# A change to a kernel

A Trainium2 kernel in raw Bass. Each change is traced through the code before it is run; then its result is given, and at the end why.

## The inputs

The reference program's inputs, by name, type and shape:

~~~text
x: float32 [12500, 256]
src: int32 [200000]
dst: int32 [200000]
L0_gnn_W: float32 [256, 512]
L0_gnn_b: float32 [256]
L0_ffn_router_w: float32 [8, 256]
L0_ffn_w1: float32 [8, 256, 256]
L0_ffn_b1: float32 [8, 256]
L0_ffn_w2: float32 [8, 256, 256]
L0_ffn_b2: float32 [8, 256]
~~~

## The kernel

This version passes the check below. Parts that the changes do not touch are left out, as marked.

~~~python
import concourse.bass as bass
from concourse import mybir
from concourse.alu_op_type import AluOpType as ALU
from contextlib import ExitStack
P = 128
N = 12500
D = 256
E = 8
EDGES = 200000
T = (N + P - 1) // P
TAIL = N - (T - 1) * P
NP = T * P
CH = 125
NCH = EDGES // CH
GC = 32
NG = NCH // GC
BITS = 7
EXP0 = 16
POW0 = 4 * 6 + 1
KEPT = 70
LATE = 4
ND = NG // 2
LAG = 2
IB = ND - LAG
PA = ND + 1
KP, KR = 100, 4
H1, H2 = 4, 25
TP = H1 * H2
assert TP >= T
KEY = 16384
B = 7
NB = T // B
G = E * (E - 1) // 2
NT = (N + G * (P - 1)) // P
AHEAD = 4
NW = (NT + AHEAD - 1) // AHEAD
EBITS = 3
ROW = D + 4
PADID = NP - 1
DEPTH = 8
BLK = 9
PAIRS = T // 2
LBANK = [2, 3, 6, 7]
TBANK = [0, 1, 4, 5]
PBANK = [4, 5, 0, 1, 6, 7]
RG = 28
ROUTED = [(n, min(RG, T - n)) for n in range(0, T, RG)]
PIECES = [(n, B) for n in range(0, T - B, B)] + [(91, 4), (95, 3)]
TURNED = [(n, t, min(2, first + more - t)) for n, (first, more) in enumerate(PIECES) for t in range(first, first + more, 2)]
OB = 7
SCALE = 64.0
EPS = 1e-5
def gathered(n):
    return 16 * sum(PIECES[k][1] for k in range(n % 2, n + 1, 2))
def turned(t):
    return sum(at < t for _, at, _ in TURNED)
class Count:
    def __init__(self, eng, sem):
        self.eng, self.sem, self.base, self.n = eng, sem, 0, 0
    def start(self, base):
        self.base, self.n = base, 0
    def done(self, instruction):
        instruction.then_inc(self.sem, 1)
        self.n += 1
    def settle(self):
        self.eng.wait_ge(self.sem, self.base + self.n)
def gnn_moe(nc, x, src_cols, edge_rows, wg, bg, rw, w1, b1, w2, b2, out):
    f32, f16, bf16, i32, u16, u8 = (mybir.dt.float32, mybir.dt.float16, mybir.dt.bfloat16, mybir.dt.int32, mybir.dt.uint16,
                               mybir.dt.uint8)
    ACT = mybir.ActivationFunctionType
    AX = mybir.AxisListType
    ds = bass.ds
    SIZE = {f32: 4, i32: 4, f16: 2, bf16: 2, u16: 2}
    agg_rows = nc.dram_tensor("agg_rows", [NP + P, D], f32).ap()
    tok_rows = nc.dram_tensor("tok_rows", [NP, ROW], f32).ap()
    key_rows = nc.dram_tensor("key_rows", [NCH, 2 * CH], i32).ap()
    ctx = ExitStack()
    with ctx:
        def sb(name, shape, dt):
            return ctx.enter_context(nc.sbuf_tensor(name, shape, dt))
        def sem(name):
            return ctx.enter_context(nc.semaphore(name))
        big = sb("big", [P, T * D * 4], u8)
        w1s = [[sb(f"w1s{w}{c}", [P, E, D], f16) for c in range(2)] for w in range(2)]
        w2s = [[sb(f"w2s{w}{c}", [P, E, D], f16) for c in range(2)] for w in range(2)]
        wgs = sb("wgs", [P, 2, 2, 2 * D], f16)
        rws = sb("rws", [P, 2, E], f32)
        b1s = sb("b1s", [P, E, 2], f32)
# ... lines 89 to 126 left out
        arena_bytes = 70656
        arena = sb("arena", [P, arena_bytes], u8)
        class Arena:
            def __init__(self, base, size):
                self.at, self.base, self.size = 0, base, size
            def take(self, shape, dt):
                n = SIZE[dt]
                for s in shape[1:]:
                    n *= s
                a = self.base[0:shape[0], self.at:self.at + n].bitcast(dt)
                self.at += (n + 31) // 32 * 32
                assert self.at <= self.size, self.at
                names = "abcdef"[:len(shape) - 1]
                if len(names) > 1:
                    a = a.rearrange(f"p ({' '.join(names)}) -> p {' '.join(names)}",
                                    **{k: s for k, s in zip(names, shape[1:])})
                return a
        xs = Arena(big, T * D * 4).take([P, T, D], f32)
        one = Arena(arena, arena_bytes)
        lo7 = one.take([CH, NCH], bf16)
        hi1 = one.take([CH, NCH], bf16)
        hi2 = one.take([CH, NCH], bf16)
        prep = Arena(arena, arena_bytes)
        prep.at = one.at
        src_rows = prep.take([P, NCH], i32)
        srcs = src_rows[0:CH, :]
        part = prep.take([CH, NCH], i32)
        quot = prep.take([CH, NCH], i32)
        oh_lo = one.take([CH, GC, P, 2], bf16)
        oh_hi = one.take([CH, GC, TP, 2], bf16)
        oh_1 = one.take([CH, GC, H1, 2], bf16)
        oh_2 = one.take([CH, GC, H2, 2], bf16)
        weigh = one.take([CH, GC, H1, 2], bf16)
        iota = one.take([P, P, 2], bf16)
        xn = one.take([P, 2, 2, D], f32)
        xh = one.take([P, 2, 2 * D], f16)
        xl = one.take([P, 2, 2 * D], f16)
        pb = one.take([P, 2, 2 * D], f32)
        wst = one.take([P, 2, 2 * D], f32)
        wgf = wst.rearrange("p k d -> p (k d)")
        onesh = one.take([P, P], f16)
        brow = one.take([P, D], f16)
        bpart = xn[0:1, 0, :, :].rearrange("p a d -> p (a d)").bitcast(f16)[:, 0:3 * D].rearrange("p (n d) -> p n d", d=D)
        brest = pb[0:1, 0, 0:D]
        late = Arena(big, T * D * 4)
        late.at = KEPT * D * 4
        vbuf = late.take([P, NG, T], f32)
        two = Arena(arena, arena_bytes)
        t32 = Arena(arena, arena_bytes).take([P, 2, B, D], f32)
        er = two.take([P, 2, B, 2 * CH], i32)
        found = two.take([P, B, CH], f32)
        wm = two.take([P, B], f32)
        wmi = two.take([P, B], i32)
        wabs = two.take([P, B], f32)
        pg = two.take([P, 2, B, D], f32)
# ... lines 182 to 199 left out
        base = three.take([64, T], bf16)
# ... lines 201 to 225 left out
        bank = [ctx.enter_context(nc.psum_tensor(f"bank{i}", [P, 512], f32)) for i in range(8)]
# ... lines 227 to 231 left out
        w_prep = sem("w_prep")
        zeroed, iota_ready, consts_ready = sem("zeroed"), sem("iota_ready"), sem("consts_ready")
        pool_done, vec_done, act_done = sem("pool_done"), sem("vec_done"), sem("act_done")
        self_taken = sem("self_taken")
        std_ready, ln_ready, var_ready = sem("std_ready"), sem("ln_ready"), sem("var_ready")
        onehots_ready, onehots_used = sem("onehots_ready"), sem("onehots_used")
        xn_ready, xt_ready, xh_ready, xl_ready = sem("xn_ready"), sem("xt_ready"), sem("xh_ready"), sem("xl_ready")
        rest_ready, w_high = sem("rest_ready"), sem("w_high")
        g_ready, self_added, agg_copied = sem("g_ready"), sem("self_added"), sem("agg_copied")
        brow_zeroed, bparts_ready, s_brows = sem("brow_zeroed"), sem("bparts_ready"), sem("s_brows")
        agg_stored = [sem("agg_stored0"), sem("agg_stored1")]
        s_brow = sem("s_brow")
        cid_ready, scaled = sem("cid_ready"), sem("scaled")
        quot_ready, hi1_ready, linear_high = sem("quot_ready"), sem("hi1_ready"), sem("linear_high")
        er_full = [sem("er_full0"), sem("er_full1")]
        er_used, gat_ready = sem("er_used"), sem("gat_ready")
        consts3_ready = sem("consts3_ready")
        s_b2, b2_scaled = sem("s_b2"), sem("b2_scaled")
        pg_full = [sem("pg_full0"), sem("pg_full1")]
        pg_used = sem("pg_used")
        t_ready, tt_ready, ttc_ready, lg_ready = sem("t_ready"), sem("tt_ready"), sem("ttc_ready"), sem("lg_ready")
        ttl_ready, rw_ready = sem("ttl_ready"), sem("rw_ready")
        rows_stored = [sem("rows_stored0"), sem("rows_stored1")]
# ... lines 255 to 273 left out
        def key_part(rows, q):
            return rows[q * KP * KR:(q + 1) * KP * KR, :].rearrange("(p r) c -> p (r c)", r=KR)
        def tokens(a, t, n):
            return a[ds(t * P, n * P), :].rearrange("(s p) d -> p s d", p=P)
        def tile(i, u, d):
            return i + (u + d) // DEPTH, (u + d) % DEPTH
        def wait_tile(eng, semaphore, i, u, more):
            count = i * DEPTH + (u + more)
            if not isinstance(count, int) or count > 0:
                eng.wait_ge(semaphore, count)
# ... lines 284 to 303 left out
        def word(eng, k):
            return eng.value_load(tab[0:1, ds(k, 1)])
        def load_experts(eng, known, i, u):
            k = u // AHEAD
            if u % AHEAD == 0 and u < NT:
                known[k] = word(eng, i * (DEPTH // AHEAD) + k)
        def experts_of(known, u):
            codes = known[u // AHEAD] >> (2 * EBITS * (u % AHEAD))
            return [codes & (E - 1), (codes >> EBITS) & (E - 1)]
        @block.sync
        def _(sp):
            def load_x(c):
                sp.dma_start(xs[:, c * x_chunk:(c + 1) * x_chunk, :], tokens(x, c * x_chunk, x_chunk)).then_inc(s_x[c], 16)
            def load_late(c):
                first = KEPT + c * LATE
                n = min(LATE, T - 1 - first)
                sp.dma_start(xs[:, first:first + n, :], tokens(x, first, n)).then_inc(s_late[c], 16)
                if first + n == T - 1:
                    sp.dma_start(xs[0:TAIL, T - 1, :], x[(T - 1) * P:N, :]).then_inc(s_late[c], 16)
            sp.dma_start(src_rows, src_cols).then_inc(s_src, 16)
            sp.wait_ge(s_src, 16)
            sp.dma_start(bgs[:, :], bg.rearrange("(a d) -> a d", a=1).broadcast_to([P, D])).then_inc(s_small, 16)
            load_x(0)
            sp.dma_start(wgf, wg).then_inc(s_wg, 16)
# ... lines 328 to 340 left out
            def load_weight(w, e, k):
                sp.dma_start(wst[:, k, :].rearrange("p (c f) -> p c f", c=2),
                             w[ds(e, 1), :, :].rearrange("e (c k) f -> k (e c) f", k=P)).then_inc(s_wst[k], 16)
            def store_agg(i, k):
                sp.wait_ge(agg_copied, i + 1)
                sp.dma_start(agg_rows[ds(2 * i * P, 2 * P), :].rearrange("(k p) d -> p k d", p=P),
                             pb[:, k, :].rearrange("p (k d) -> p k d", k=2)).then_inc(agg_stored[k], 16)
            def store_and_load(i, k, w, e):
                store_agg(i, k)
                sp.wait_ge(w_prep, i - IB)
                load_weight(w, e, k)
# ... lines 352 to 376 left out
            sp.dma_start(b2t.rearrange("p e d -> p (e d)"),
                         b2.rearrange("(a e) d -> a (e d)", a=1).broadcast_to([P, E * D])).then_inc(s_b2, 16)
            for n, (first, more) in enumerate(PIECES):
                sp.wait_ge(t_ready, first + more)
                sp.dma_start(tok_rows[first * P:(first + more) * P, 0:D].rearrange("(s p) d -> p s d", p=P),
                             t32[:, n % 2, 0:more, :]).then_inc(rows_stored[n % 2], 16)
            sp.wait_ge(meta_ready, 1)
            sp.dma_start(tok_rows[:, D:ROW].rearrange("(t p) m -> p t m", p=P), meta[:, :, :]).then_inc(meta_stored, 16)
            for k in range(DEPTH):
                sp.wait_ge(out_stored[k], 16 * len(range(k, NT, DEPTH)))
        @block.gpsimd
        def _(pool):
            did = Count(pool, pool_done)
            gp = nc.gpsimd
            gp.iota(iota, [[1, P], [0, 2]], 0, 0, allow_small_or_imprecise_dtypes=True).then_inc(iota_ready, 1)
            gp.memset(brow, 0.0).then_inc(brow_zeroed, 1)
            for j in range(GC):
                gp.memset(weigh.rearrange("p (g c) h q -> p g c h q", g=2)[:, :, j // 2, :, j % 2],
                          2.0 ** (BITS * j + EXP0 - 127)).then_inc(iota_ready, 1)
            gp.memset(onesh, 1.0).then_inc(consts_ready, 1)
            did.done(gp.iota(pow2[:, :].bitcast(f32), [[4, NG]], POW0, 0, allow_small_or_imprecise_dtypes=True))
            gp.memset(eps[:, :], EPS).then_inc(iota_ready, 1)
            did.done(gp.memset(minus1[:, :], -1.0))
            gp.iota(nid[:, :], [[P, T]], 0, 1, allow_small_or_imprecise_dtypes=True).then_inc(consts_ready, 1)
            did.done(gp.memset(ident[:, :], 0.0))
            did.done(gp.memset(identh[:, :], 0.0))
            did.done(gp.memset(nidenth[:, :], 0.0))
            did.done(gp.memset(idents[:, :], 0.0))
            did.settle()
            gp.tensor_scalar(pow2[:, :], pow2[:, :].bitcast(f32), float(1 << 23), None, ALU.mult).then_inc(consts_ready, 1)
            for m, v in ((ident, 1.0), (identh, 1.0), (nidenth, -1.0), (idents, SCALE)):
                gp.affine_select(out=m[:, :], in_=m[:, :], compare_op=ALU.not_equal, fill=v, base=0,
                                 pattern=[[-1, P]], channel_multiplier=1).then_inc(consts_ready, 1)
            gp.iota(kcode, [[KEY, CH]], KEY, 0).then_inc(consts3_ready, 1)
            def early_norm(p, k):
                of = ds(2 * p, 2)
# ... lines 413 to 421 left out
                did.settle()
                gp.tensor_tensor(nmr[:, of], negm[:, k, :], rstd[:, of], ALU.mult).then_inc(ln_ready, 1)
            did.done(gp.memset(tri, 1.0))
            gp.memset(ones, 1.0).then_inc(consts3_ready, 1)
            did.done(gp.memset(qr[:, :], 1.0))
            did.settle()
            gp.memset(qr[0:32, :], float(P)).then_inc(consts3_ready, 1)
            gp.iota(iota2[:, :, :], [[1, P], [0, 2]], 0, 0, allow_small_or_imprecise_dtypes=True).then_inc(consts3_ready, 1)
            gp.iota(tval[:, :], [[1, T]], 0, 0, allow_small_or_imprecise_dtypes=True).then_inc(consts3_ready, 1)
            did.done(gp.memset(identg[:, :, :], 0.0))
            gp.iota(jrow[:, :], [[1, NT]], 0, 0, allow_small_or_imprecise_dtypes=True).then_inc(consts3_ready, 1)
            gp.iota(pone[:, :], [[1, 1]], 1, 1, allow_small_or_imprecise_dtypes=True).then_inc(consts3_ready, 1)
            did.done(gp.memset(steps[:, 0:1], 0.0))
            did.done(gp.memset(steps[:, 1:2], 1.0))
            gp.iota(rank, [[-1, E]], E, 0, allow_small_or_imprecise_dtypes=True).then_inc(consts3_ready, 1)
            did.settle()
            gp.affine_select(out=tri, in_=tri, compare_op=ALU.is_gt, fill=0.0, base=0,
                             pattern=[[1, P]], channel_multiplier=-1).then_inc(consts3_ready, 1)
            early_norm(0, 0)
            pool.wait_ge(linear_high, 2)
            pool.wait_ge(s_small, 48)
            did.done(gp.tensor_scalar(brest, bgs[0:1, 0:D], SCALE, None, ALU.mult))
# ... lines 444 to 489 left out
            for n, (first, more) in enumerate(PIECES):
                pool.wait_ge(gat_ready, (first + more - 1) // B + 1)
                if n >= 2:
                    pool.wait_ge(pg_used, n - 1)
# ... lines 494 to 497 left out
            def gather_tile(j):
                gp.indirect_dma_start(xg[:, j % DEPTH, :], None, tok_rows,
                                      bass.IndirectOffsetOnAxis(gidx[:, j:j + 1], 0)).then_inc(xg_full[j % DEPTH], 16)
# ... lines 501 to 513 left out
        def _(act):
            sc = nc.scalar
            def take_groups(d):
                act.wait_ge(onehots_used, 2 * d + 2)
                sums = bank[4][:, 0:2 * TP].bitcast(u16).rearrange("p (g t h) -> p g t h", g=2, h=2)
                for h in range(2):
                    g = 2 * d + h
                    last = sc.activation(vbuf[:, ds(g, 1), :].rearrange("p a t -> p (a t)"), sums[:, h, 0:T, 1], ACT.Copy,
                                         scale=pow2[:, ds(g, 1)].bitcast(f32))
                last.then_inc(scaled, 1)
# ... lines 524 to 526 left out
            def row(t):
                return xs[:, ds(t, 1), :].rearrange("p a d -> p (a d)")
            def sums(p, k):
                for h in range(2):
                    last = sc.activation(junk[h], row(2 * p + h), ACT.Identity, accum_out=sumb[:, k, h:h + 1])
                return last
            def means(k):
                adid.done(sc.activation(negm[:, k, :], sumb[:, k, :], ACT.Copy, scale=-1.0 / D))
            def squares(p, k):
                for h in range(2):
                    last = sc.activation(junk[2 + h], row(2 * p + h), ACT.Square, bias=negm[:, k, h:h + 1],
                                         accum_out=sqb[:, k, h:h + 1])
                return last
            def root(k):
                sc.activation(stdb[:, k, :], sqb[:, k, :], ACT.Sqrt, bias=eps[:, :], scale=1.0 / D).then_inc(std_ready, 1)
            def deviation(p, k):
                act.wait_ge(var_ready, p - PA + 1)
                sc.activation(stdb[:, k, :], mvb[:, k, :, 1], ACT.Sqrt, bias=eps[:, :]).then_inc(std_ready, 1)
            def take_self(i, k):
                sc.activation(xs[:, ds(2 * i, 2), :].rearrange("p a d -> p (a d)"), bank[2 + k][:, :], ACT.Copy,
                              scale=1.0 / SCALE).then_inc(self_taken, 1)
            def normalise(i, k):
                for h in range(2):
                    t = 2 * i + h
                    sc.activation(xn[:, k, h, :], xs[:, ds(t, 1), :].rearrange("p a d -> p (a d)"), ACT.Identity,
                                  bias=nmr[:, ds(t, 1)], scale=rstd[:, ds(t, 1)]).then_inc(xn_ready, 1)
            def take_high(i, k, first):
                act.wait_ge(xt_ready, i + 1)
                if not first:
                    act.wait_ge(g_ready, i - 1)
                sc.activation(xh[:, k, :], bank[k][:, :], ACT.Copy).then_inc(xh_ready, 1)
            def take_low(i, k, first):
                act.wait_ge(rest_ready, i + 1)
                if not first:
                    act.wait_ge(g_ready, i - 1)
                sc.activation(xl[:, k, :], bank[7][:, :], ACT.Copy).then_inc(xl_ready, 1)
            def take_products(i, k, first):
                act.wait_ge(g_ready, i + 1)
                if not first:
                    act.wait_ge(agg_stored[k], 8 * (i - k))
                sc.activation(pb[:, k, :], bank[5 + k][:, :], ACT.Copy, scale=1.0 / SCALE).then_inc(agg_copied, 1)
            def high_weight(m, k, ws, e):
                act.wait_ge(s_wst[k], 8 * (m - k) + 16)
                for c in range(2):
                    last = sc.activation(ws[0][c][:, ds(e, 1), :].rearrange("p e f -> p (e f)"),
                                         wst[:, k, c * D:(c + 1) * D], ACT.Copy, scale=SCALE)
                last.then_inc(w_high, 1)
            def act_pair(d, k, groups=True, ws=None, e=None):
                known = isinstance(d, int)
                i = d - LAG
                ahead = groups and (not known or d + 2 < PA)
                if ahead:
                    adid.start(before_pairs + 3 * d)
                    adid.done(sums(d + 2, k))
                if not groups and (not known or d + 1 < T // 2):
                    deviation(d + 1, 1 - k)
                if groups:
                    take_groups(d)
                if not known or 0 <= i + 1 < T // 2:
                    take_high(i + 1, 1 - k, known and i + 1 < 2)
                if ahead:
                    adid.settle()
                if not known or d < T // 2:
                    act.wait_ge(ln_ready, d + 1)
                if ahead:
                    means(k)
                    adid.settle()
                if known and d == 0:
                    act.wait_ge(s_brows, 48)
                if not known or d < T // 2:
                    normalise(d, k)
                if ahead:
                    adid.done(squares(d + 2, k))
                    adid.settle()
                    root(k)
                if not known or i >= 0:
                    take_products(i, k, known and i < 2)
                if groups and (not known or i >= 0):
                    take_self(i, k)
                if groups and (not known or i + 1 >= 0):
                    take_low(i + 1, 1 - k, known and i + 1 < 2)
                if ws is not None:
                    high_weight(d - ND, 1 - k, ws, e)
            act.wait_ge(quot_ready, 1)
            sc.activation(hi1, quot, ACT.Copy).then_inc(hi1_ready, 1)
            act.wait_ge(iota_ready, 2 + GC)
            act.wait_ge(s_x[0], 16)
            adid.done(sums(0, 0))
            adid.settle()
            means(0)
            adid.done(sums(1, 1))
            adid.settle()
            means(1)
            adid.settle()
            adid.done(squares(0, 0))
# ... lines 622 to 627 left out
            act.wait_ge(s_small, 48)
            sc.activation(bpart[:, 0, :], bgs[0:1, 0:D], ACT.Copy, scale=SCALE).then_inc(linear_high, 1)
            act.wait_ge(s_wg, 16)
            sc.activation(wgs[:, 0, :, :].rearrange("p a b -> p (a b)"), wgf, ACT.Copy, scale=SCALE).then_inc(linear_high, 1)
            act.wait_ge(consts_ready, 7)
            for d in range(4):
                act_pair(d, d % 2)
            for c in range(1, 2 * PA // x_chunk + 1):
                act.wait_ge(s_x[c], 16)
            with act.Fori(2, ND // 2) as j:
                for k in range(2):
                    act_pair(2 * j + k, k)
            act_pair(ND - 1, (ND - 1) % 2)
            for m in range(E):
                act_pair(ND + m, (ND + m) % 2, groups=False, ws=w1s, e=m)
            act.wait_ge(s_keys, 64)
            for m in range(E, 2 * E):
                act_pair(ND + m, (ND + m) % 2, groups=False, ws=w2s, e=m - E)
            for d in range(ND + 2 * E, T // 2 + LAG):
                act_pair(d, d % 2, groups=False)
            def copy_transposed(m):
                _, t, n = TURNED[m]
                act.wait_ge(tt_ready, t + n)
                if m >= 4:
                    act.wait_ge(lg_ready, m - 3)
                sc.activation(tTh[:, m % 4, 0:n * D], bank[TBANK[m % 4]][:, 0:n * D], ACT.Copy).then_inc(ttc_ready, 1)
            m = 0
            for n, (first, more) in enumerate(PIECES):
                if n == 2:
                    act.wait_ge(s_b2, 16)
                    flat = b2t.rearrange("p e d -> p (e d)")
                    sc.activation(flat, flat, ACT.Copy, scale=SCALE).then_inc(b2_scaled, 1)
                act.wait_ge(var_ready, T // 2 - PA + n + 1)
                sc.activation(std[:, first:first + more], mv[:, first:first + more, 1], ACT.Sqrt,
# ... lines 662 to 676 left out
            act.wait_ge(m2_ready, 1)
            sc.activation(e2v, m2, ACT.Exp, scale=1.0 / SCALE).then_inc(lexp_ready, 1)
            for k in range(PAIRS // OB):
                act.wait_ge(onhi_ready, k + 1)
# ... lines 681 to 687 left out
            def high_tokens(i, u):
                wait_tile(act, xd_ready, i, u, 1)
                wait_tile(act, h_ready, i, u, -3)
                sc.activation(xth[:, u % 4, :], bank[u % 2][:, 0:2 * P], ACT.Copy).then_inc(xth_ready, 1)
            def high_hidden(i, u):
                wait_tile(act, gelu_ready, i, u, 1)
                wait_tile(act, y_ready, i, u, -3)
                sc.activation(hh[:, u % 4, :], h32[:, u % 2, :], ACT.Copy).then_inc(hh_ready, 1)
            def gelu(i, u, e):
                wait_tile(act, h_ready, i, u, 1)
                wait_tile(act, hl_ready, i, u, -1)
                for x in range(2):
                    for f in range(2):
                        at = (2 * x + f) * P
                        last = sc.activation(h32[:, u % 2, at:at + P], bank[2 + u % 2][:, at:at + P], ACT.Gelu,
                                             bias=b1s[:, ds(e[x], 1), f], scale=1.0 / SCALE)
                last.then_inc(gelu_ready, 1)
            def first_bias(i, u, e):
                if not isinstance(i, int) or i > 0:
                    act.wait_ge(out_stored[u], 16 * i)
                sc.activation(ob[:, u, :], b2t[:, ds(e[0], 1), :].rearrange("p a d -> p (a d)"), ACT.Identity,
                              bias=xg[:, u, D + 1:D + 2], scale=xg[:, u, D + 2:D + 3]).then_inc(bias_ready, 1)
            def act_step(i, u, j, known):
                if j is None or 0 <= j - 1 < NT:
                    high_hidden(*tile(i, u, -1))
                if j is None or j + 2 < NT:
                    high_tokens(*tile(i, u, 2))
                if j is None or 0 <= j < NT:
                    e = experts_of(known, u if j is None else j)
                    first_bias(i, u, e)
                    gelu(i, u, e)
            schedule(act, act_step)
        @block.tensor
        def _(pe):
            mm = nc.tensor.matmul
            pe.wait_ge(consts_ready, 7)
            def groups_of_chunks(d):
                pe.wait_ge(onehots_ready, d + 1)
                if not isinstance(d, int) or d > 0:
                    pe.wait_ge(scaled, d)
                for h in range(2):
                    for c in range(GC):
                        at = (h * GC + c) // 2
                        last = mm(bank[4][:, h * TP:(h + 1) * TP], oh_lo[:, at, :, c % 2], oh_hi[:, at, :, c % 2],
                                  start=(c == 0), stop=(c == GC - 1))
                    last.then_inc(onehots_used, 1)
            def node_linear(i, k, first, early):
                pe.wait_ge(xl_ready, i + 1)
                if not first:
                    if early:
                        pe.wait_ge(self_taken, i - 1)
                    elif i >= IB + 2:
                        pe.wait_ge(self_added, i - IB - 1)
                    else:
                        pe.wait_ge(self_taken, i - 1)
                    pe.wait_ge(agg_copied, i - 1)
                for h in range(2):
                    mm(bank[5 + k][:, h * D:(h + 1) * D], onesh, brow, start=True, stop=False)
                    if early:
                        mm(bank[2 + k][:, h * D:(h + 1) * D], idents[:, :],
                           xs[:, ds(2 * i + h, 1), :].rearrange("p a d -> p (a d)"), start=True, stop=False)
                    n = 0
                    for c in range(2):
                        for a, w in ((xh, 0), (xh, 1), (xl, 0)):
                            for to, half in ((bank[2 + k], 0), (bank[5 + k], 1)):
                                last = mm(to[:, h * D:(h + 1) * D], a[:, k, h * D + c * P:h * D + (c + 1) * P],
                                          wgs[:, w, c, half * D:(half + 1) * D],
                                          start=(not early and half == 0 and n == 0), stop=(n == 5))
                            n += 1
                last.then_inc(g_ready, 1)
            def node_transposes(i, k, first):
                pe.wait_ge(xn_ready, 2 * i + 2)
                if not first:
                    pe.wait_ge(xl_ready, i - 1)
                for h in range(2):
                    for c in range(2):
                        last = mm(bank[k][:, h * D + c * P:h * D + (c + 1) * P], xn[:, k, h, c * P:(c + 1) * P],
                                  ident[:, :], start=True, stop=True)
                last.then_inc(xt_ready, 1)
            def node_rest(i, k, first=False):
                if not first:
                    pe.wait_ge(xl_ready, i)
                for h in range(2):
                    for c in range(2):
                        mm(bank[7][:, h * D + c * P:h * D + (c + 1) * P], xn[:, k, h, c * P:(c + 1) * P],
                           ident[:, :], start=(h == 0 and c == 0), stop=False)
                pe.wait_ge(xh_ready, i + 1)
                mm(bank[7][:, :], nidenth[:, :], xh[:, k, :], start=False, stop=True).then_inc(rest_ready, 1)
            def pe_pair(d, k, groups=True):
                known = isinstance(d, int)
                i = d - LAG
# ... lines 779 to 840 left out
            def count(n):
                pe.wait_ge(hot_ready, n + 1)
                first, more = ROUTED[n]
                for t in range(first, first + more):
                    last = mm(bank[2][0:G, t:t + 1], hot[:, t // 2, :, t % 2], ones[:, 0:1], start=True, stop=True)
                return last
            def places_in(n, lhs, what, k):
                first, end = blocks[n]
                return mm(bank[PBANK[n]][:, 0:(end - first) * 2 * G], lhs,
                          what[:, first:end, :, :].rearrange("p t g q -> p (t g q)"), start=(k == 0), stop=(k == 1))
# ... lines 851 to 857 left out
            pe.wait_ge(nt_ready, 1)
            mm(bank[2][0:G, 100:101], tri[0:G, 0:G], ntb[:, 0:1], start=True, stop=True).then_inc(start_ready, 1)
            pe.wait_ge(spread_ready, 1)
            for n in range(6):
# ... lines 862 to 877 left out
            def tile_in(i, u):
                wait_tile(pe, xtl_ready, i, u, -1)
                pe.wait_ge(xg_full[u], 16 * i + 16)
                for c in range(2):
                    last = nc.tensor.transpose(bank[u % 2][:, c * P:(c + 1) * P], xg[:, u, c * P:(c + 1) * P], ident[:, :])
                last.then_inc(xd_ready, 1)
# ... lines 884 to 893 left out
            def second_layer(e):
                parts = {}
                for x in range(2):
                    for w in range(2):
                        for c in range(2):
                            parts[x, w, c] = w2s[w][c][:, ds(e[x], 1), :].rearrange("p a d -> p (a d)")
                            pe.lower_ap(parts[x, w, c])
                return parts
# ... lines 902 to 914 left out
            def tile_out(i, u, parts):
                wait_tile(pe, hl_ready, i, u, 1)
                wait_tile(pe, o_ready, i, u, -1)
                for x in range(2):
                    to = bank[4 + u % 2][:, x * D:(x + 1) * D]
                    n = 0
                    for c in range(2):
                        for a, w in ((hh, 0), (hl, 0), (hh, 1)):
                            at = (2 * x + c) * P
                            last = mm(to, a[:, u % 4, at:at + P], parts[x, w, c], start=(n == 0), stop=(n == 5))
                            n += 1
                last.then_inc(y_ready, 1)
            def pe_step(i, u, j, known):
                if j is None or j + 2 < NT:
                    tile_in(*tile(i, u, 2))
                if j is None or 0 <= j < NT:
                    tile_hidden(i, u, first_layer(experts_of(known, u if j is None else j)))
                if j is None or 0 <= j - 2 < NT:
                    tile_out(*tile(i, u, -2), second_layer(experts_of(known, (u if j is None else j) - 2)))
            schedule(pe, pe_step)
        @block.vector
        def _(dve):
            ve = nc.vector
            did = Count(dve, vec_done)
            def step(instruction):
                did.done(instruction)
                did.settle()
            dve.wait_ge(s_src, 16)
            step(ve.tensor_scalar(part, srcs, 7, None, ALU.logical_shift_right))
            ve.tensor_scalar(quot, part, 1.0 / H2, -0.48, ALU.mult, ALU.add).then_inc(quot_ready, 1)
            did.done(ve.scalar_tensor_tensor(lo7, part, -float(P), srcs, ALU.mult, ALU.add))
            dve.wait_ge(quot_ready, 1)
            did.done(ve.scalar_tensor_tensor(hi2, quot, -float(H2), part, ALU.mult, ALU.add))
            def statistics(p, k):
                for h in range(2):
                    last = ve.bn_stats(bst3[:, 2 * k + h, :], xs[:, ds(2 * p + h, 1), :].rearrange("p a d -> p (a d)"))
                did.done(last)
            def variance(k):
                for h in range(2):
                    last = ve.bn_aggr(mvb[:, k, h, :], bst3[:, 2 * k + h, :])
                last.then_inc(var_ready, 1)
            def layer_norm(p, k):
                of = ds(2 * p, 2)
                dve.wait_ge(std_ready, p + 1)
                step(ve.reciprocal(rstd[:, of], stdb[:, k, :]))
                ve.scalar_tensor_tensor(nmr[:, of], mvb[:, k, :, 0], -1.0, rstd[:, of], ALU.mult, ALU.mult
                                        ).then_inc(ln_ready, 1)
            def pairs(table, d):
                return table[:, ds(2 * d * GC, 2 * GC)].rearrange("p (c q) -> p c q", q=2).unsqueeze(2)
            def low_onehots(d, h):
                of = slice(h * GC // 2, (h + 1) * GC // 2)
                ve.tensor_tensor(oh_lo[:, of, :, :], iota[0:CH, :, :].unsqueeze(1).broadcast_to([CH, GC // 2, P, 2]),
                                 lo7[:, ds((2 * d + h) * GC, GC)].rearrange("p (c q) -> p c q", q=2).unsqueeze(2)
                                 .broadcast_to([CH, GC // 2, P, 2]), ALU.is_equal)
            def first_high(d):
                did.done(ve.tensor_tensor(oh_1, iota[0:CH, 0:H1, :].unsqueeze(1).broadcast_to([CH, GC, H1, 2]),
                                          pairs(hi1, d).broadcast_to([CH, GC, H1, 2]), ALU.is_equal))
            def second_high(d):
                ve.tensor_tensor(oh_2, iota[0:CH, 0:H2, :].unsqueeze(1).broadcast_to([CH, GC, H2, 2]),
                                 pairs(hi2, d).broadcast_to([CH, GC, H2, 2]), ALU.is_equal)
            def weigh_high():
                did.done(ve.tensor_tensor(oh_1, oh_1, weigh, ALU.mult))
            def high_products():
                for a in range(H1):
                    last = ve.tensor_tensor(oh_hi[:, :, a * H2:(a + 1) * H2, :], oh_2,
                                            oh_1[:, :, a:a + 1, :].broadcast_to([CH, GC, H2, 2]), ALU.mult)
                last.then_inc(onehots_ready, 1)
            def add_self(i, k):
                dve.wait_ge(g_ready, i + 1)
                xp = xs[:, ds(2 * i, 2), :].rearrange("p a d -> p (a d)")
                ve.scalar_tensor_tensor(xp, bank[2 + k][:, :], 1.0 / SCALE, xp, ALU.mult, ALU.add
                                        ).then_inc(self_added, 1)
            def low_pair(i, k):
                dve.wait_ge(xh_ready, i + 1)
                dve.wait_ge(g_ready, i - 1)
                ve.tensor_tensor(xl[:, k, :], bank[k][:, :], xh[:, k, :], ALU.subtract).then_inc(xl_ready, 1)
            def low_weight(m, k, ws, e):
                dve.wait_ge(w_high, m + 1)
                for c in range(2):
                    high, low = (ws[n][c][:, ds(e, 1), :].rearrange("p e f -> p (e f)") for n in range(2))
                    last = ve.scalar_tensor_tensor(low, wst[:, k, c * D:(c + 1) * D], SCALE, high, ALU.mult, ALU.subtract)
                last.then_inc(w_prep, 1)
            latest = latest_found[:, :]
            def edge_step(d, k, base):
                known = isinstance(d, int)
                more = not known or d < ND - 1
                did.start(base)
                high_products()
                if more:
                    dve.wait_ge(onehots_ready, d + 1)
                    first_high(d + 1)
                    second_high(d + 1)
                if more:
                    did.settle()
                    weigh_high()
                    for h in range(2):
                        dve.wait_ge(onehots_used, 2 * d + 1 + h)
                        low_onehots(d + 1, h)
                    did.settle()
                else:
                    dve.wait_ge(scaled, ND - 1)
                    left = NG - 2
                    while left % 2 == 0:
                        left //= 2
                        step(ve.tensor_tensor(vbuf[:, 0:left, :], vbuf[:, 0:left, :], vbuf[:, left:2 * left, :], ALU.max))
                    step(ve.tensor_tensor(latest, vbuf[:, 0, :], vbuf[:, 1, :], ALU.max))
                    for g in range(2, left):
                        step(ve.tensor_tensor(latest, latest, vbuf[:, g, :], ALU.max))
            dve.wait_ge(iota_ready, 2 + GC)
            did.settle()
            second_high(0)
            dve.wait_ge(hi1_ready, 1)
            first_high(0)
            did.settle()
            weigh_high()
            for h in range(2):
                low_onehots(0, h)
            did.settle()
            per = 2
            for d in range(4):
                edge_step(d, d % 2, did.base + did.n)
            before = did.base + did.n - 4 * per
            with dve.Fori(2, ND // 2) as j:
                for k in range(2):
                    edge_step(2 * j + k, k, before + per * (2 * j + k))
            edge_step(ND - 1, (ND - 1) % 2, before + per * (ND - 1))
            for c in range(len(s_x)):
                dve.wait_ge(s_x[c], 16)
            def node_step(d):
# ... lines 1044 to 1046 left out
                if d + 1 < T // 2:
                    statistics(d + 1, (d + 1) % 2)
                    did.settle()
                    variance((d + 1) % 2)
                if ND - 1 <= d - LAG < T // 2:
                    low_pair(d - LAG, d % 2)
                if d - LAG - 1 >= IB:
# ... lines 1054 to 1060 left out
            dve.wait_ge(consts3_ready, 10)
            dve.wait_ge(scaled, ND)
            did.settle()
            for g in (NG - 2, NG - 1):
# ... lines 1065 to 1078 left out
            for b in range(NB):
# ... lines 1080 to 1093 left out
                step(ve.tensor_scalar(wmi, wmi, KEY - 1, None, ALU.bitwise_and))
                ve.tensor_tensor(gat[:, of], wmi, wabs, ALU.add).then_inc(gat_ready, 1)
                for d in steps_left[2 * b + 3:2 * b + 4]:
                    node_step(d)
            def route(c):
# ... lines 1099 to 1101 left out
                def wide(a):
                    return a[:, of].unsqueeze(2).broadcast_to([P, n, E])
# ... lines 1104 to 1126 left out
                ve.tensor_tensor(hot[:, pairs_of, :, :], iota2[:, 1:G + 1, :].unsqueeze(1).broadcast_to([P, n // 2, G, 2]),
                                 pidp[:, of].rearrange("p (t q) -> p t q", q=2).unsqueeze(2).broadcast_to([P, n // 2, G, 2]),
                                 ALU.is_equal).then_inc(hot_ready, 1)
            def low_turned(upto):
                while low_turned.done < upto:
# ... lines 1132 to 1229 left out
            def two(row, k):
                return row[:, 2 * OB * k:2 * OB * (k + 1)].rearrange("p (t q) -> p t q", q=2).unsqueeze(2)
# ... lines 1232 to 1255 left out
            def low_tokens(i, u):
                wait_tile(dve, xth_ready, i, u, 1)
                wait_tile(dve, h_ready, i, u, -3)
                ve.tensor_tensor(xtl[:, u % 4, :], bank[u % 2][:, 0:2 * P], xth[:, u % 4, :], ALU.subtract
                                 ).then_inc(xtl_ready, 1)
            def low_hidden(i, u):
                wait_tile(dve, hh_ready, i, u, 1)
                wait_tile(dve, y_ready, i, u, -3)
                ve.tensor_tensor(hl[:, u % 4, :], h32[:, u % 2, :], hh[:, u % 4, :], ALU.subtract).then_inc(hl_ready, 1)
            def second_bias(i, u, e):
                wait_tile(dve, bias_ready, i, u, 1)
                ve.scalar_tensor_tensor(ob[:, u, :], b2t[:, ds(e[1], 1), :].rearrange("p a d -> p (a d)"),
                                        xg[:, u, D + 3:D + 4], ob[:, u, :], ALU.mult, ALU.add).then_inc(biases_ready, 1)
            def residual(i, u):
                wait_tile(dve, biases_ready, i, u, 1)
                ve.scalar_tensor_tensor(ob[:, u, :], xg[:, u, 0:D], xg[:, u, D:D + 1], ob[:, u, :], ALU.mult, ALU.add
                                        ).then_inc(res_ready, 1)
            def first_expert(i, u):
                wait_tile(dve, y_ready, i, u, 1)
                wait_tile(dve, res_ready, i, u, 1)
                ve.scalar_tensor_tensor(ob[:, u, :], bank[4 + u % 2][:, 0:D], xg[:, u, D + 2:D + 3], ob[:, u, :],
                                        ALU.mult, ALU.add).then_inc(oa_ready, 1)
            def second_expert(i, u):
                wait_tile(dve, oa_ready, i, u, 1)
                ve.scalar_tensor_tensor(ob[:, u, :], bank[4 + u % 2][:, D:2 * D], xg[:, u, D + 3:D + 4], ob[:, u, :],
                                        ALU.mult, ALU.add).then_inc(o_ready, 1)
# ... lines 1282 to 1298 left out
def kernel(x, src, dst, L0_gnn_W, L0_gnn_b, L0_ffn_router_w, L0_ffn_w1, L0_ffn_b1, L0_ffn_w2, L0_ffn_b2):
# ... lines 1300 to 1319 left out
    args = [nc.dram_tensor(k, v.shape, mb.dt.from_np(v.dtype), kind="ExternalInput").ap() for k, v in arrays.items()]
    out = nc.dram_tensor("out", (N, D), mb.dt.float32, kind="ExternalOutput").ap()
# ... lines 1322 to 1324 left out
~~~

## The check

Each version is built for the chip and then run in the instruction-level simulator with its race detector on. The run must end, and the outputs must be finite and agree with the reference within bounds. A version can fail by a data race, a semaphore race, a deadlock, NaN or inf, wrong values, a read of memory that it has not written, or a refusal by the build. The simulator fills memory that was never written with NaN and refuses most reads of bytes that still belong to an earlier tile. The race detector takes semaphore waits and drains, with what follows from them, as order. Queue order serves between TensorE's matmuls and transposes, except in the row-tile case below; on another engine it does not order a compute instruction's write after an earlier compute instruction's read, whatever the distance. It also counts as data races, when nothing orders them, two engines on one PSUM bank and 32-partition quadrant, reads included; two matmuls from different row tiles of one tiling mode into one bank and quadrant; and two Pool instructions in which different Q7 cores both read or both write the same 16 partitions, the cores being counted from each operand's start partition. A wait on an engine's compute instruction covers its earlier compute instructions. Most reads of SBUF or PSUM bytes last written under another tensor's name are refused, padding included.

## Change 1, to the kernel above

~~~diff
--- before.py
+++ after.py
@@ -23,6 +23,8 @@
 LAG = 2
 IB = ND - LAG
 PA = ND + 1
+WD = 8
+ONE8 = 0x38
 KP, KR = 100, 4
 H1, H2 = 4, 25
 TP = H1 * H2
@@ -65,8 +67,8 @@
     def settle(self):
         self.eng.wait_ge(self.sem, self.base + self.n)
 def gnn_moe(nc, x, src_cols, edge_rows, wg, bg, rw, w1, b1, w2, b2, out):
-    f32, f16, bf16, i32, u16, u8 = (mybir.dt.float32, mybir.dt.float16, mybir.dt.bfloat16, mybir.dt.int32, mybir.dt.uint16,
-                               mybir.dt.uint8)
+    f32, f16, bf16, i32, u16, u8, f8 = (mybir.dt.float32, mybir.dt.float16, mybir.dt.bfloat16, mybir.dt.int32, mybir.dt.uint16,
+                               mybir.dt.uint8, mybir.dt.float8e4)
     ACT = mybir.ActivationFunctionType
     AX = mybir.AxisListType
     ds = bass.ds
@@ -143,16 +145,24 @@
                 return a
         xs = Arena(big, T * D * 4).take([P, T, D], f32)
         one = Arena(arena, arena_bytes)
-        lo7 = one.take([CH, NCH], bf16)
-        hi1 = one.take([CH, NCH], bf16)
-        hi2 = one.take([CH, NCH], bf16)
+        block_of = one.take([CH, NCH], u16)
+        word_of = one.take([CH, NCH], u16)
+        byte_of = one.take([CH, NCH], u16)
+        hi1 = one.take([CH, NCH], u16)
+        hi2 = one.take([CH, NCH], u16)
         prep = Arena(arena, arena_bytes)
         prep.at = one.at
         src_rows = prep.take([P, NCH], i32)
-        srcs = src_rows[0:CH, :]
-        part = prep.take([CH, NCH], i32)
-        quot = prep.take([CH, NCH], i32)
-        oh_lo = one.take([CH, GC, P, 2], bf16)
+        srcs = src_rows[0:CH, :].bitcast(u16).rearrange("p (n q) -> p n q", q=2)[:, :, 0]
+        node = prep.take([CH, NCH], u16)
+        part = prep.take([CH, NCH], u16)
+        odd = prep.take([CH, NCH], u16)
+        oh_lo = one.take([CH, 2 * GC, WD, WD], u16)
+        oh_lo8 = oh_lo.rearrange("p c a w -> p (c a w)").bitcast(f8).rearrange("p (c n) -> p c n", n=P)
+        oh_word = one.take([CH, 2 * GC, WD], bf16)
+        oh_block = one.take([CH, 2 * GC, WD, 2], bf16)
+        digit = one.take([CH, 2, 3, 2 * GC, 2], u16)
+        iota8 = one.take([P, WD], bf16)
         oh_hi = one.take([CH, GC, TP, 2], bf16)
         oh_1 = one.take([CH, GC, H1, 2], bf16)
         oh_2 = one.take([CH, GC, H2, 2], bf16)
@@ -242,7 +252,8 @@
         agg_stored = [sem("agg_stored0"), sem("agg_stored1")]
         s_brow = sem("s_brow")
         cid_ready, scaled = sem("cid_ready"), sem("scaled")
-        quot_ready, hi1_ready, linear_high = sem("quot_ready"), sem("hi1_ready"), sem("linear_high")
+        tables_ready, linear_high = sem("tables_ready"), sem("linear_high")
+        digits_ready, digits_used = sem("digits_ready"), sem("digits_used")
         er_full = [sem("er_full0"), sem("er_full1")]
         er_used, gat_ready = sem("er_used"), sem("gat_ready")
         consts3_ready = sem("consts3_ready")
@@ -389,6 +400,7 @@
             did = Count(pool, pool_done)
             gp = nc.gpsimd
             gp.iota(iota, [[1, P], [0, 2]], 0, 0, allow_small_or_imprecise_dtypes=True).then_inc(iota_ready, 1)
+            gp.iota(iota8, [[1, WD]], 0, 0, allow_small_or_imprecise_dtypes=True).then_inc(iota_ready, 1)
             gp.memset(brow, 0.0).then_inc(brow_zeroed, 1)
             for j in range(GC):
                 gp.memset(weigh.rearrange("p (g c) h q -> p g c h q", g=2)[:, :, j // 2, :, j % 2],
@@ -571,6 +583,13 @@
                     last = sc.activation(ws[0][c][:, ds(e, 1), :].rearrange("p e f -> p (e f)"),
                                          wst[:, k, c * D:(c + 1) * D], ACT.Copy, scale=SCALE)
                 last.then_inc(w_high, 1)
+            def take_digits(d, k):
+                if not isinstance(d, int) or d >= 2:
+                    act.wait_ge(digits_used, d - 1)
+                for n, table in enumerate((word_of, byte_of, block_of)):
+                    last = sc.activation(digit[:, k, n, :, :], table[:, ds(2 * GC * d, 2 * GC)].unsqueeze(2)
+                                         .broadcast_to([CH, 2 * GC, 2]), ACT.Copy)
+                last.then_inc(digits_ready, 1)
             def act_pair(d, k, groups=True, ws=None, e=None):
                 known = isinstance(d, int)
                 i = d - LAG
@@ -580,6 +599,8 @@
                     adid.done(sums(d + 2, k))
                 if not groups and (not known or d + 1 < T // 2):
                     deviation(d + 1, 1 - k)
+                if groups and (not known or d + 2 < ND):
+                    take_digits(d + 2, k)
                 if groups:
                     take_groups(d)
                 if not known or 0 <= i + 1 < T // 2:
@@ -607,9 +628,10 @@
                     take_low(i + 1, 1 - k, known and i + 1 < 2)
                 if ws is not None:
                     high_weight(d - ND, 1 - k, ws, e)
-            act.wait_ge(quot_ready, 1)
-            sc.activation(hi1, quot, ACT.Copy).then_inc(hi1_ready, 1)
-            act.wait_ge(iota_ready, 2 + GC)
+            act.wait_ge(tables_ready, 1)
+            for d in range(2):
+                take_digits(d, d)
+            act.wait_ge(iota_ready, 3 + GC)
             act.wait_ge(s_x[0], 16)
             adid.done(sums(0, 0))
             adid.settle()
@@ -634,10 +656,11 @@
                 act_pair(d, d % 2)
             for c in range(1, 2 * PA // x_chunk + 1):
                 act.wait_ge(s_x[c], 16)
-            with act.Fori(2, ND // 2) as j:
+            with act.Fori(2, ND // 2 - 1) as j:
                 for k in range(2):
                     act_pair(2 * j + k, k)
-            act_pair(ND - 1, (ND - 1) % 2)
+            for d in range(ND - 3, ND):
+                act_pair(d, d % 2)
             for m in range(E):
                 act_pair(ND + m, (ND + m) % 2, groups=False, ws=w1s, e=m)
             act.wait_ge(s_keys, 64)
@@ -727,8 +750,8 @@
                     pe.wait_ge(scaled, d)
                 for h in range(2):
                     for c in range(GC):
-                        at = (h * GC + c) // 2
-                        last = mm(bank[4][:, h * TP:(h + 1) * TP], oh_lo[:, at, :, c % 2], oh_hi[:, at, :, c % 2],
+                        at = h * GC + c
+                        last = mm(bank[4][:, h * TP:(h + 1) * TP], oh_lo8[:, at, :], oh_hi[:, at // 2, :, c % 2],
                                   start=(c == 0), stop=(c == GC - 1))
                     last.then_inc(onehots_used, 1)
             def node_linear(i, k, first, early):
@@ -940,11 +963,16 @@
                 did.done(instruction)
                 did.settle()
             dve.wait_ge(s_src, 16)
-            step(ve.tensor_scalar(part, srcs, 7, None, ALU.logical_shift_right))
-            ve.tensor_scalar(quot, part, 1.0 / H2, -0.48, ALU.mult, ALU.add).then_inc(quot_ready, 1)
-            did.done(ve.scalar_tensor_tensor(lo7, part, -float(P), srcs, ALU.mult, ALU.add))
-            dve.wait_ge(quot_ready, 1)
-            did.done(ve.scalar_tensor_tensor(hi2, quot, -float(H2), part, ALU.mult, ALU.add))
+            step(ve.tensor_copy(node, srcs))
+            ve.tensor_scalar(word_of, node, 1, WD - 1, ALU.logical_shift_right, ALU.bitwise_and)
+            did.done(ve.tensor_scalar(odd, node, 1, None, ALU.bitwise_and))
+            did.done(ve.tensor_scalar(part, node, BITS, None, ALU.logical_shift_right))
+            ve.tensor_scalar(block_of, node, 4, WD - 1, ALU.logical_shift_right, ALU.bitwise_and)
+            dve.wait_ge(vec_done, did.n - 1)
+            ve.tensor_scalar(byte_of, odd, float(255 * ONE8), float(ONE8), ALU.mult, ALU.add).then_inc(tables_ready, 1)
+            did.settle()
+            step(ve.tensor_scalar(hi1, part, 1.0 / H2, -0.48, ALU.mult, ALU.add))
+            did.done(ve.scalar_tensor_tensor(hi2, hi1, -float(H2), part, ALU.mult, ALU.add))
             def statistics(p, k):
                 for h in range(2):
                     last = ve.bn_stats(bst3[:, 2 * k + h, :], xs[:, ds(2 * p + h, 1), :].rearrange("p a d -> p (a d)"))
@@ -961,11 +989,24 @@
                                         ).then_inc(ln_ready, 1)
             def pairs(table, d):
                 return table[:, ds(2 * d * GC, 2 * GC)].rearrange("p (c q) -> p c q", q=2).unsqueeze(2)
-            def low_onehots(d, h):
-                of = slice(h * GC // 2, (h + 1) * GC // 2)
-                ve.tensor_tensor(oh_lo[:, of, :, :], iota[0:CH, :, :].unsqueeze(1).broadcast_to([CH, GC // 2, P, 2]),
-                                 lo7[:, ds((2 * d + h) * GC, GC)].rearrange("p (c q) -> p c q", q=2).unsqueeze(2)
-                                 .broadcast_to([CH, GC // 2, P, 2]), ALU.is_equal)
+            def digit_of(k, n):
+                return digit[:, k, n, :, :].unsqueeze(2).broadcast_to([CH, 2 * GC, WD // 2, 2])
+            words_split = oh_word.rearrange("p c (w q) -> p c w q", q=2)
+            def eq_words(d, k):
+                dve.wait_ge(digits_ready, d + 1)
+                did.done(ve.tensor_tensor(words_split, iota8[0:CH, :].rearrange("p (w q) -> p w q", q=2).unsqueeze(1)
+                                          .broadcast_to([CH, 2 * GC, WD // 2, 2]), digit_of(k, 0), ALU.is_equal))
+            def eq_blocks(k):
+                ve.tensor_tensor(oh_block, iota[0:CH, 0:WD, :].unsqueeze(1).broadcast_to([CH, 2 * GC, WD, 2]),
+                                 digit[:, k, 2, :, :].unsqueeze(2).broadcast_to([CH, 2 * GC, WD, 2]), ALU.is_equal)
+            def word_bytes(k):
+                ve.tensor_tensor(words_split, words_split, digit_of(k, 1), ALU.mult).then_inc(digits_used, 1)
+            def low_onehots(h):
+                of = slice(h * GC, (h + 1) * GC)
+                shape = [CH, GC, WD, WD // 2, 2]
+                return ve.tensor_tensor(oh_lo[:, of, :, :].rearrange("p c a (w q) -> p c a w q", q=2),
+                                        words_split[:, of, :, :].unsqueeze(2).broadcast_to(shape),
+                                        oh_block[:, of, :, :].unsqueeze(3).broadcast_to(shape), ALU.mult)
             def first_high(d):
                 did.done(ve.tensor_tensor(oh_1, iota[0:CH, 0:H1, :].unsqueeze(1).broadcast_to([CH, GC, H1, 2]),
                                           pairs(hi1, d).broadcast_to([CH, GC, H1, 2]), ALU.is_equal))
@@ -1001,16 +1042,22 @@
                 did.start(base)
                 high_products()
                 if more:
+                    did.settle()
+                    eq_words(d + 1, 1 - k)
+                    eq_blocks(1 - k)
                     dve.wait_ge(onehots_ready, d + 1)
                     first_high(d + 1)
+                    dve.wait_ge(vec_done, base + 1)
+                    word_bytes(1 - k)
                     second_high(d + 1)
-                if more:
                     did.settle()
                     weigh_high()
-                    for h in range(2):
-                        dve.wait_ge(onehots_used, 2 * d + 1 + h)
-                        low_onehots(d + 1, h)
-                    did.settle()
+                    dve.wait_ge(digits_used, d + 2)
+                    dve.wait_ge(onehots_used, 2 * d + 1)
+                    low_onehots(0)
+                    dve.wait_ge(onehots_used, 2 * d + 2)
+                    dve.wait_ge(vec_done, base + 3)
+                    did.done(low_onehots(1))
                 else:
                     dve.wait_ge(scaled, ND - 1)
                     left = NG - 2
@@ -1020,17 +1067,19 @@
                     step(ve.tensor_tensor(latest, vbuf[:, 0, :], vbuf[:, 1, :], ALU.max))
                     for g in range(2, left):
                         step(ve.tensor_tensor(latest, latest, vbuf[:, g, :], ALU.max))
-            dve.wait_ge(iota_ready, 2 + GC)
+            dve.wait_ge(iota_ready, 3 + GC)
+            first_high(0)
             did.settle()
             second_high(0)
-            dve.wait_ge(hi1_ready, 1)
-            first_high(0)
-            did.settle()
             weigh_high()
-            for h in range(2):
-                low_onehots(0, h)
-            did.settle()
-            per = 2
+            eq_words(0, 0)
+            eq_blocks(0)
+            did.settle()
+            word_bytes(0)
+            dve.wait_ge(digits_used, 1)
+            low_onehots(0)
+            did.done(low_onehots(1))
+            per = 4
             for d in range(4):
                 edge_step(d, d % 2, did.base + did.n)
             before = did.base + did.n - 4 * per
~~~

### Trace

1. The hunks in order.
   - Constants: `WD = 8`, `ONE8 = 0x38`; `f8` is added.
   - Arena `one`: `lo7`, `hi1`, `hi2` in bf16 become five u16 tables. `prep` now holds `src_rows`, `node`, `part`, `odd`. `oh_lo` becomes u16 words with an f8 view. `oh_word`, `oh_block`, `digit`, `iota8` are new.
   - Semaphores: `quot_ready` and `hi1_ready` go; `tables_ready`, `digits_ready`, `digits_used` come.
   - Pool: one more iota, into `iota8`, counted on `iota_ready`.
   - ACT: `take_digits` is added and called in `act_pair`; the `hi1` copy goes; the loop ends two pairs earlier, with three pairs unrolled.
   - PE: the stationary operand is `oh_lo8[:, at, :]`; the banks do not change.
   - DVE: new table preparation, one-hot builders, `edge_step` order, prologue, and `per = 4`.

2. Space. `one` takes 16000 (tables), 8192 (`oh_lo`), 1024, 2048, 1536, 32 (`iota8` padded), 12800 (`oh_hi`), 512, 3200, 512, 512, 4096, 2048, 2048, 4096, 4096, 256 and 512. That is 63520 of 70656 bytes. The takes fit by over 7 KiB.

3. Values. A node has bit 0 as byte parity, bits 1 to 3 as word and bits 4 to 6 as block. `word_of` shifts by 1 and masks 7; `block_of` shifts by 4 and masks 7. For odd = 1, `byte_of` is 255*56 + 56 = 14336 = 0x3800; for odd = 0 it is 0x0038. Both are exact in bf16, so `oh_word` times byte stays exact. Stored to u16, one byte is 0x38 at position block*16 + word*2 + parity, which is the node's low 7 bits. Under an exponent bias of 7, 0x38 is 1.0. The encoding is consistent.

4. Loop counts. NCH = 1600, NG = 50, ND = 25. ACT runs d = 0..3, then j = 2..10 giving 4..21, then 22, 23, 24. Every pair appears once. `take_digits(d + 2, k)` runs while d + 2 < 25, so the last is table 24 at d = 22, and `digits_ready` ends at 25. DVE waits `digits_ready` at d + 1 for each `eq_words(d, k)`, the last at 25. The counts match.

5. Is the double buffer of `digit` safe? `take_digits(2, 0)` waits `digits_used >= 1`, raised by `word_bytes(0)` in the prologue. `eq_words` and `eq_blocks` stand ahead of that increment on the DVE, and a wait on a compute instruction covers its engine's earlier compute instructions. At d = 10, `take_digits(12, 0)` waits 11, raised by `word_bytes` for table 10. No cycle appears: that increment comes in `edge_step(9)`, which needs nothing from ACT's pair 10.

6. Does `edge_step` wait correctly with `per = 4`? Its `done` calls are `eq_words` (1), `first_high` (2), `weigh_high` (3), `low_onehots(1)` (4). `did.settle()` after `high_products` waits `base`, so the prior `low_onehots` has finished reading `oh_word` and `oh_block` before they are rewritten. `vec_done` at base + 1 precedes the in-place `word_bytes`. `onehots_ready` at d + 1 precedes the rewriting of `oh_1` and `oh_2`. `digits_used` at d + 2 precedes `low_onehots(0)`. The wait at base + 3 covers `weigh_high` before the next `high_products`. The in-loop order holds.

7. Where does `prep` lie against the new buffers of `one`? `prep.at = one.at` is taken after the five tables, at 16000. The intervals are:
   - `src_rows` 16000 to 22400; `node` 22400 to 25600; `part` 25600 to 28800; `odd` 28800 to 32000.
   - `oh_lo` 16000 to 24192; `oh_word` 24192 to 25216; `oh_block` 25216 to 27264; `digit` 27264 to 28800; `iota8` 28800 to 28816; `oh_hi` 28832 to 41632.

   So `digit` is the tail of `part`, and `iota8` is the first 16 bytes of `odd`. Sharing is harmless only where order separates the uses.

8. `iota8` against `odd`. Pool's second instruction is `gp.iota(iota8, [[1, WD]], 0, 0, ...).then_inc(iota_ready, 1)`, with no wait before it. The DVE writes `did.done(ve.tensor_scalar(odd, node, 1, None, ALU.bitwise_and))` after `dve.wait_ge(s_src, 16)` and a `vec_done` settle only. Could `s_src` order Pool? It is raised by SP's DMA of `src_cols`, issued without waiting for Pool. `dve.wait_ge(iota_ready, 3 + GC)` stands after the whole table preparation, so it cannot order the earlier write of `odd`. Two engines write bytes 28800 to 28816 of partitions 0 to 124 with nothing between. The `byte_of` read of `odd` is also unordered against the iota. In the likely timing the DMA is slower than the iota, so `iota8` ends up holding parities, and the word comparison breaks too.

9. Did the old layout have this? Old `prep` ran from 9600 to 28800, while old `oh_lo` and `oh_hi` covered 9600 to 38784, both written by the DVE after its own settles. `weigh` and `iota`, the first Pool-written buffers of `one`, lay beyond 42000. The placement of a Pool constant inside the scratch is new.

10. `digit` against `part`. ACT does `act.wait_ge(tables_ready, 1)` then `take_digits(0, 0)`, writing 27264 to 28032, and `take_digits(1, 1)`, writing 28032 to 28800, neither waiting for more (d < 2). `tables_ready` is raised by the `byte_of` instruction. After it the DVE still runs `step(ve.tensor_scalar(hi1, part, ...))` and the `hi2` instruction, which read all of `part`. Columns 832 to 1599 of `part` lie under `digit`. ACT's write has no wait on those reads, so it is a second unordered pair, and one that could also spoil `hi1` and `hi2`.

11. Do the other overlaps close? `node`, `src_rows` and `part` against `oh_lo`, `oh_word`, `oh_block`: all later writers are DVE, behind settles that follow the last reads. `odd` against `oh_hi`: `byte_of` finishes long before `high_products`, and a later settled DVE count covers it. These are ordered.

12. Operands. PE takes an f8 stationary with a bf16 moving operand; the Trainium skill does not say whether that mix is refused, so no finding rests on it. The TensorE write stays in bank 4 as before. `iota8` in bf16 on Pool lies in SBUF, which it may write.

13. Weighing. No deadlock or counting fault was found. The `iota8`/`odd` pair and the `digit`/`part` pair are unordered on every schedule, so the detector should report them whatever the timing. Corrupted word digits would give wrong values as a consequence. The forecast is a data race, met first in the opening table preparation.

Verdict before the run: it fails with a data race (chance of passing: 4 in 100).

### Result

The version failed with a data race.

~~~text
RaceCondition: Single-core race (core 0)
WRITE(arena) without proper synchronization with prior op WRITE(arena) which is Pool instruction #7, but this WRITE is only synchronized with Pool instructions through #4.
Prior Instruction I-254 :  PL Iota out=[dt.bfloat16@arena_set+14400:[[35328, 128], [1, 8]]] pattern=[[1, 8]] base=0 channel_multiplier=0  update:S[iota_ready]++1
Current Instruction I-21876 : DVE TensorScalarPtr out=[dt.uint16@arena_set+14400:[[35328, 125], [1, 1600]]] in=[dt.uint16@arena_set+11200:[[35328, 125], [1, 1600]], 1] op0=AluOpType.bitwise_and reverse0=False op1=AluOpType.bypass reverse1=False apply_transpose=False is_tensor_scalar_addr=False is_scalar_tensor_tensor=False is_tensor_tensor_scan=False negate_second_output=False  update:S[vec_done]++1
~~~

## Trying a fix

Step 8 found this: Pool's Iota I-254 and the DVE's I-21876 both write at `arena_set+14400`, byte 28800, where `iota8` meets `odd`. Step 10's `digit`/`part` pair has the same cause. The scratch must lie only under buffers first written by the settled DVE.

~~~diff
--- before.py
+++ after.py
@@ -160,9 +160,9 @@
         oh_lo = one.take([CH, 2 * GC, WD, WD], u16)
         oh_lo8 = oh_lo.rearrange("p c a w -> p (c a w)").bitcast(f8).rearrange("p (c n) -> p c n", n=P)
+        oh_hi = one.take([CH, GC, TP, 2], bf16)
         oh_word = one.take([CH, 2 * GC, WD], bf16)
         oh_block = one.take([CH, 2 * GC, WD, 2], bf16)
         digit = one.take([CH, 2, 3, 2 * GC, 2], u16)
         iota8 = one.take([P, WD], bf16)
-        oh_hi = one.take([CH, GC, TP, 2], bf16)
         oh_1 = one.take([CH, GC, H1, 2], bf16)
         oh_2 = one.take([CH, GC, H2, 2], bf16)
~~~

`oh_lo` then takes 16000 to 24192 and `oh_hi` 24192 to 36992, so `prep`, ending at 32000, meets only these two. The DVE writes both after settles that cover the scratch reads. `digit` and `iota8` end at 41632, and the total stays 63520. The risk is a fault in left-out lines, where later arenas reuse the moved bytes, or a second fault in the new digit path; the counts recounted there hold, so a pass is likely. Chance of passing: 80 in 100.

The patched version passed the check.

The run confirms that with `oh_hi` taken before `digit` and `iota8` nothing is reported, in left-out lines either; the patched version was not run on a chip. It cures the fault: no wait is added, the arena total is unchanged, and no part of the change is lost. "The scratch must lie only under buffers first written by the settled DVE" is too strong: a buffer first written by ACT or Pool could share the bytes too, if a wait ordered that write after the scratch's last use.

## Why change 1 failed

The rule, from the check, is that two engines that access the same bytes, at least one of them writing, need an order by semaphore waits or drains. In the earlier passing kernel the Pool constants `weigh` and `iota` stood beyond the scratch.

A chip can be harmed: the Trainium skill says engines run in parallel and order only through semaphores. If `odd` lands last, as is likely, `iota8` holds parities and the word comparison is wrong. That outcome was not run.

The trace in hindsight. The forecast of a data race was right. Steps 7 and 8 decided it.

Step 2 is false in "over 7 KiB": 70656 - 63520 = 7136 bytes, under 7168; the total itself recounts correctly. Step 13 is false in "Corrupted word digits": ACT writes `digit` after `tables_ready`, which covers the earlier write of `part`; the exposed data are the comparison row `iota8`, through `odd` the table `byte_of`, and through `part` the tables `hi1` and `hi2`.

The second pair, in step 10, follows from the code but was in no message. The patched version lacks it too, since `digit`, now at 40064, clears `part`, 25600 to 28800; no run tested that pair alone. Step 12's doubt on f8 with bf16 is settled for build and simulator only. The finding of steps 7 and 8 rests on printed lines; the absence of a cycle in step 5 also leans on `pe_pair`, whose body is mostly left out.

To carry over. When a change inserts buffers into an arena whose scratch starts at the same running offset, compute both sets of byte ranges and, for each overlap, check that the first write of the new buffer, by whichever engine, is ordered after the scratch's last use, constants filled at start-up included.
